# Image patch embedding, rotary attention and top-4 mixture-of-experts block with residuals

A Trainium2 kernel in raw Bass, and a series of changes to it. Each change is traced through the code, then its result is given.

The kernel embeds 64 images into 1024 tokens in 8 tiles, runs attention with layer norms and a router, and then an 8-expert feed-forward whose products are split into high and low parts. Vector, Scalar and Pool walk one list of stages, `order`; PE walks `pe_order`, a slightly rearranged copy, and after the first 8 steps these four run `loop` for the remaining expert blocks. Most PSUM results outside the expert blocks pass through four ring banks: `put` gives each job its bank and its release counts, `claim` makes PE wait for earlier releases, and `arrived` and `taken` make readers and later users wait. In an expert block, PE fills gate and up, Vector and Scalar form the activation, Scalar and Pool split it into `ah` and `al`, and PE's `down` runs three steps behind. Counting semaphores order all of this, each wait naming the count it needs.

## The inputs

The reference program's inputs, by name, type and shape:

~~~text
x: float32 [64, 3, 64, 64]
L0_tok_W: float32 [256, 768]
L0_tok_b: float32 [256]
L0_tok_pos_emb: float32 [16, 256]
L0_attn_w_in: float32 [768, 256]
L0_attn_w_out: float32 [256, 256]
L0_attn_ln_gamma: float32 [256]
L0_attn_ln_beta: float32 [256]
L0_ffn_router_weight: float32 [8, 256]
L0_ffn_router_bias: float32 [8]
L0_ffn_gate_up_proj: float32 [8, 1024, 256]
L0_ffn_gate_up_proj_bias: float32 [8, 1024]
L0_ffn_down_proj: float32 [8, 256, 512]
L0_ffn_down_proj_bias: float32 [8, 256]
~~~

## The kernel

This version passes the check below. Parts that the changes do not touch are left out, as marked.

~~~python
from contextlib import ExitStack
import numpy as np
import concourse.bass as bass
from concourse import mybir
P = 128
ALU = mybir.AluOpType
ACT = mybir.ActivationFunctionType
AX = mybir.AxisListType.X
F32 = mybir.dt.float32
F32R = mybir.dt.float32r
BF16 = mybir.dt.bfloat16
IMAGES, CH, IMG, PS = 64, 3, 64, 16
GRID = IMG // PS
SEQ = GRID * GRID
TOK = IMAGES * SEQ
NT = TOK // P
HALF = TOK // 2
TPH = NT // 2
D = 256
DK = D // P
FEAT = CH * PS * PS
FK = FEAT // P
HEADS, DH = 16, 16
SCALE = 1.0 / 4.0
EXPERTS, INNER, TOPK = 8, 512, 4
IC = INNER // P
ALPHA, LIMIT = 1.702, 7.0
EPS = 1e-5
QKV = 5 * D
GU = DK * 2 * INNER
WCOLS = GU + IC * D
WROW = WCOLS + 2 * IC
PIECE = 512
PIECES = WCOLS // PIECE
GU_PIECES = GU // PIECE
C_ID, C_MASK, C_EVEN, C_ODD, C_COS, C_SIN, C_TRI = 0, 128, 160, 161, 162, 178, 194
C_COLS = C_TRI + EXPERTS * EXPERTS
def stages():
    def chunk(half, c, what):
        return [(kind, (half, c)) for kind in what]
    def values(half):
        return [("v", t) for t in range(half * TPH, half * TPH + TPH)]
    qq, kk = ("q", "qs"), ("k", "ks")
    order = [("tok", 0), ("tok", 1), ("norm1", 0), ("tok", 2), ("wsplit", 0), ("norm1", 1), ("x1T", 0), ("tok", 3),
             ("norm1", 2), ("x1T", 1), ("tok", 4), ("norm1", 3), ("x1T", 2), ("x1T", 3), ("wsplit", 1), ("tok", 5)]
    for c in range(DK):
        order += chunk(0, c, qq + kk)
    order += values(0)
    while_scores = {0: [("norm1", 4), ("norm1", 5)], 1: [("norm1", 6)], 2: [("norm1", 7)]}
    while_weights = {0: [("x1T", 4), ("tok", 6)], 1: [("x1T", 5), ("tok", 7), ("x1T", 6)],
                     2: [("x1T", 7)] + chunk(1, 0, qq), 3: chunk(1, 1, qq) + chunk(1, 0, kk) + chunk(1, 1, kk),
                     4: values(1), 5: [("split", 0), ("split", 1)], 6: [("split", 2), ("lgT", 0)],
                     7: [("cTf", 0), ("cT", 0), ("split", 5)]}
    before_mix = {5: [("logits", 0)], 6: [("split", 3), ("split", 4)]}
    for t in range(NT):
        if t == NT - 1:
            order += [("router", 0)]
        order += [("scores", t)]
        if t >= 2:
            order += [("spread3", t - 2)]
        if t >= 1:
            order += [("yT", t - 1)]
        order += while_scores.get(t, [])
        if t >= 2:
            order += [("norm3", t - 2)]
        order += [("mask", t)]
        if t >= 2:
            order += [("x2T", t - 2)]
        order += while_weights.get(t, [])
        if t >= 1:
            order += [("proj", t - 1)]
        order += [("den", t)] + before_mix.get(t, [])
        if t >= 1:
            order += [("norm2", t - 1)]
        order += [("mix", t)]
    last = NT - 1
    order += [("spread3", last - 1), ("step", 0), ("yT", last), ("norm3", last - 1), ("x2T", last - 1), ("proj", last),
              ("norm2", last), ("step", 1), ("spread3", last), ("norm3", last), ("step", 2), ("x2T", last),
              ("step", 3), ("logits", 1), ("step", 4), ("lgT", 1), ("router", 1), ("cTf", 1), ("cT", 1),
              ("step", 5), ("share1", 0), ("step", 6), ("step", 7)]
    return order
def tensor_stages(order):
    for late, step in (([("x2T", NT - 1)], 3), ([("cTf", 1), ("cT", 1)], 5)):
        order = [s for s in order if s not in late]
        at = order.index(("step", step)) + 1
        order = order[:at] + late + order[at:]
    return order
RELEASES = {"tok": 1, "x1T": 1, "q": 2, "qs": 1, "k": 2, "ks": 1, "v": 1, "yT": 1, "proj": 1, "x2T": 1, "logits": 1,
            "lgT": 1, "cT": 1, "cTf": 1, "mix": 4, "out": 1}
RING = 4
LAG = 3
def build(nc, A_x, A_wtok, A_tokb, A_pos, A_wqkv, A_wo, A_gamma, A_beta, A_rw, A_rb, A_wffn, A_bdown, A_const,
          A_sel, out):
    order = stages()
    pe_order = tensor_stages(order)
    sums = [s for s in order if s[0] in ("qs", "ks")]
    jobs = [s for s in pe_order if s[0] in RELEASES]
    overlapped = {s for s in pe_order[pe_order.index(("step", 0)):] if s[0] in RELEASES}
    outputs = [("out", t) for t in range(NT)]
    number = {job: n for n, job in enumerate(jobs + outputs)}
    place, through, before, total = {}, {}, {}, [0] * RING
    turn = 0
    def put(job, used):
        place[job] = used
        before[job] = {b: total[b] for b in used}
        for b in used:
            total[b] += RELEASES[job[0]] // len(used)
        through[job] = {b: total[b] for b in used}
    for job in jobs:
        if job[0] == "mix":
            put(job, [0, 1, 2, 3])
        elif job in overlapped:
            put(job, [RING - 1])
        else:
            put(job, [turn % RING])
            turn += 1
    experts_from = list(total)
    for job in outputs:
        put(job, [2 if job[1] < TPH else job[1] % RING])
    with ExitStack() as ctx:
        def sb(name, shape, dt=F32):
            return ctx.enter_context(nc.sbuf_tensor(name, shape, dt))
        def sem(name):
            return ctx.enter_context(nc.semaphore(name))
        banks = [ctx.enter_context(nc.psum_tensor(f"bank{i}", [P, 512], F32)) for i in range(RING)]
        scores = ctx.enter_context(nc.psum_tensor("scores", [P, 4, 512], F32))
# ... lines 127 to 188 left out
        above, equal = (a[:, 0:TPH * EXPERTS * EXPERTS] for a in (pos, tokb))
        rank = sb("rank", [P, NT, EXPERTS])
        comb = sb("comb", [P, NT, EXPERTS])
        rest = sb("rest", [P, NT, EXPERTS])
        parts = sb("parts", [P, NT, 3, EXPERTS], BF16)
        cT = sb("cT", [P, TOK], BF16)
        flat_x1 = x1[0:EXPERTS].rearrange("p t n -> p (t n)")
        cTf = [flat_x1[:, 0:HALF], flat_x1[:, 3 * HALF:4 * HALF]]
        lgT = [flat_x1[:, HALF:2 * HALF], flat_x1[:, 2 * HALF:3 * HALF]]
        wtok_in, const_in, rows_in, wqkv_in, small_in = (sem(n) for n in ("wtok_in", "const_in", "rows_in",
                                                                         "wqkv_in", "small_in"))
        patch_in = [sem(f"patch_in{i}") for i in range(4)]
        raw_in = [sem(f"raw_in{i}") for i in range(2)]
        ready = sem("ring_ready")
        free = [sem(f"ring_free{i}") for i in range(RING)]
        chain, pchain, cz_ready = sem("dve_chain"), sem("pool_chain"), sem("cz_ready")
        wqh_ready, rwh_ready, rwl_ready = sem("wqh_ready"), sem("rwh_ready"), sem("rwl_ready")
        wql_ready = [sem(f"wql_ready{i}") for i in range(DK)]
        share_ready, zeroed = sem("share_ready"), sem("zeroed")
        identb_ready = sem("identb_ready")
        var_ready = [sem(f"var_ready{i}") for i in range(3)]
        rstd_ready = [sem(f"rstd_ready{i}") for i in range(3)]
        x1_ready, xhi_ready, x2_ready, x2hi_ready = sem("x1_ready"), sem("xhi_ready"), sem("x2_ready"), sem("x2hi_ready")
        roped = sem("roped")
        scored, exped, p_ready, den_ready = sem("scored"), sem("exped"), sem("p_ready"), sem("den_ready")
        plain_ready, zn_ready, h1_ready = sem("plain_ready"), sem("zn_ready"), sem("h1_ready")
        lsub_ready, ex_ready = sem("lsub_ready"), sem("ex_ready")
        comb_ready, parts_ready = sem("comb_ready"), sem("parts_ready")
# ... lines 217 to 221 left out
        def bank(job):
            return banks[place[job][0]]
        def arrived(eng, job):
            eng.wait_ge(ready, number[job] + 1)
        def freed(job):
            return free[place[job][0]]
        def taken(eng, job):
            for b in place[job]:
                eng.wait_ge(free[b], through[job][b])
        block = ctx.enter_context(nc.Block())
        @block.sync
        def _(sp):
            sp.dma_start(wtok, A_wtok.rearrange("p (c k) n -> p c k n", c=DK)).then_inc(wtok_in, 16)
            sp.dma_start(patches[:, 0], A_x[0]).then_inc(patch_in[0], 16)
            sp.dma_start(patches[:, 1], A_x[1]).then_inc(patch_in[1], 16)
            sp.dma_start(pos[:], A_pos).then_inc(rows_in, 16)
            sp.dma_start(tokb[:], A_tokb.partition_broadcast(P)).then_inc(rows_in, 16)
            sp.dma_start(const[:], A_const).then_inc(const_in, 16)
            sp.dma_start(patches[:, 2], A_x[2]).then_inc(patch_in[2], 16)
            sp.dma_start(raw[1][:, 0:DK * QKV], A_wqkv).then_inc(wqkv_in, 16)
            sp.dma_start(patches[:, 3], A_x[3]).then_inc(patch_in[3], 16)
            for dst, src in ((rw, A_rw), (gamma, A_gamma.partition_broadcast(P)), (beta, A_beta.partition_broadcast(P)),
                             (rb, A_rb.partition_broadcast(P)), (wo, A_wo), (bdown, A_bdown), (sel, A_sel)):
                sp.dma_start(dst[:], src).then_inc(small_in, 16)
            for t in range(4, NT):
                arrived(sp, ("tok", t - 4))
                sp.dma_start(patches[:, t % 4], A_x[t]).then_inc(patch_in[t % 4], 16)
            arrived(sp, ("tok", NT - 1))
            sp.dma_start(raw[0][:], A_wffn[0]).then_inc(raw_in[0], 16)
            for k in range(DK):
                sp.wait_ge(wql_ready[k], 1)
            sp.wait_ge(scored, TPH)
            sp.dma_start(raw[1][:], A_wffn[1]).then_inc(raw_in[1], 16)
            with sp.Fori(1, EXPERTS // 2) as it:
                for i in range(2):
                    sp.wait_ge(wlo_ready, it * (2 * PIECES) + (i - 1) * PIECES)
                    sp.dma_start(raw[i][:], A_wffn[bass.ds(it * 2 + i, 1)].rearrange("e p n -> (e p) n"))\
                        .then_inc(raw_in[i], 16)
            for t in range(NT):
                taken(sp, ("out", t))
                sp.dma_start(out[t * P:(t + 1) * P, :], h[:, t]).then_inc(out_done, 16)
            sp.wait_ge(out_done, 16 * NT)
        PER = 2 * 2 * IC
        LAST = EXPERTS // 2 - 1
        FIRST = sum(kind == "step" for kind, _ in order)
        def loop(eng, step, output):
            with eng.Fori(0, LAST) as it:
                for p in range(FIRST, FIRST + PER):
                    step(it, p)
            for p in range(FIRST, PER + IC):
                step(LAST, p)
                if p >= PER:
                    output(p - PER)
            for t in range(IC, NT):
                output(t)
        def no_output(t):
            pass
        def beyond(it, p):
            return isinstance(it, int) and (it == LAST and p >= PER or it == 0 and p < 0)
        def begins(it, p, slots):
            return isinstance(it, int) and it == 0 and p < slots
        def split_piece(it, p):
            k = p % (2 * IC) - 2
            if k < 0 or isinstance(it, int) and it == LAST and p >= 2 * IC:
                return None
            return it * 2 + p // (2 * IC) + 1, (p // (2 * IC) + 1) % 2, k
        @block.tensor
        def _(pe):
            def claim(job):
                for b in place[job]:
                    if before[job][b]:
                        pe.wait_ge(free[b], before[job][b])
            def split_product(dst, wh, wl, xhi, xlo, first, last):
                nc.tensor.matmul(dst, wh, xhi, start=first, stop=False)
                nc.tensor.matmul(dst, wh, xlo, start=False, stop=False)
                return nc.tensor.matmul(dst, wl, xhi, start=False, stop=last)
            def gate_up(it, p):
# ... lines 299 to 304 left out
                for src, ps in ((0, gate_ps), (1, up_ps)):
                    if not begins(it, p, 2):
                        pe.wait_ge((gate_done, up_done)[src], it * PER + p - 1)
                    for c in range(DK):
                        col = c * 2 * INNER + src * INNER + m * P
# ... lines 310 to 313 left out
            def down(it, p):
                e, m, s = (p // (2 * IC)) % 2, p % IC, p % 4
                if p % (2 * IC) == 0:
                    n = (it * 2 + p // (2 * IC) + 1) * PIECES
                    pe.wait_ge(whi_ready, n)
                    pe.wait_ge(wlo_ready, n)
                if begins(it, p, 1):
                    pe.wait_ge(free[0], experts_from[0])
                    pe.wait_ge(free[1], experts_from[1])
                biased = m == 0 and begins(it, p, 2 * IC)
                if biased:
                    taken(pe, ("cTf", p // IC))
                pe.wait_ge(al_ready, it * PER + p + 1)
                for c in range(DK):
                    if m == 0 and not begins(it, p, 1):
                        pe.wait_ge(y_added, it * (PER // IC * DK) + (p // IC - 1) * DK + c + 1)
                    if biased:
                        nc.tensor.matmul(y_ps[c][:], bdown[:, c * P:(c + 1) * P], cTf[p // IC], start=True, stop=False)
                    col = GU + m * D + c * P
                    last = split_product(y_ps[c][:], whi[e][:, col:col + P], wlo[e][:, col:col + P],
                                         ah[:, s], al[:, s], m == 0 and not biased, m == IC - 1)
                last.then_inc(down_done, 1)
            def share(it, unit):
                half = unit % 2
                if not begins(it, unit, 2):
                    pe.wait_ge(a_done, it * PER + (unit - 1) * IC)
                nc.tensor.matmul(share_ps[half][:], sel[:, bass.ds(it * 2 + unit // 2, 1)].rearrange("p e n -> p (e n)"),
                                 cT[:, half * HALF:(half + 1) * HALF], start=True, stop=True).then_inc(share_ready, 1)
            def step(it, p):
                if not beyond(it, p):
                    gate_up(it, p)
                if p % IC == 2 and p > IC and not beyond(it, p + IC):
                    share(it, p // IC + 1)
                if not beyond(it, p - LAG):
                    down(it, p - LAG)
            def output(t):
                job = ("out", t)
                claim(job)
                if t == 0:
                    pe.wait_ge(a_done, EXPERTS * 2 * IC - IC)
                    pe.wait_ge(y_added, EXPERTS * 2 * DK - DK)
                if t == TPH:
                    pe.wait_ge(a_done, EXPERTS * 2 * IC)
                    pe.wait_ge(y_added, EXPERTS * 2 * DK)
                for c in range(DK):
                    last = nc.tensor.transpose(bank(job)[:, c * P:(c + 1) * P], yacc[:, c, t * P:(t + 1) * P], ident)
                last.then_inc(ready, 1)
            for kind, at in pe_order:
                job = (kind, at)
                if kind in RELEASES:
                    claim(job)
                if kind == "tok":
                    if at == 0:
                        pe.wait_ge(wtok_in, 16)
                    pe.wait_ge(patch_in[at % 4], 16 * (at // 4 + 1))
                    for k in range(FK):
                        last = nc.tensor.matmul(bank(job)[:, 0:D], patches[:, at % 4, k, :], wtok[:, k // 3, k % 3, :],
                                                start=(k == 0), stop=(k == FK - 1))
                    last.then_inc(ready, 1)
                elif kind in ("x1T", "x2T", "yT"):
                    if kind == "x1T":
                        pe.wait_ge(x1_ready, at + 1)
                        src = x1[:, at]
                        if at == 0:
                            pe.wait_ge(const_in, 16)
                    elif kind == "x2T":
                        pe.wait_ge(x2_ready, at + 1)
# ... lines 381 to 408 left out
                elif kind == "scores":
                    half, i0 = at // TPH, at % TPH * P
                    if at % TPH == 0:
                        for c in range(DK):
                            taken(pe, ("q", (half, c)))
                            taken(pe, ("k", (half, c)))
                        pe.wait_ge(roped, 4 * (half + 1))
                    if at >= 1:
                        pe.wait_ge(exped, at)
                    left, right = (kr, qn[half]), (qz[half], kz[half])
                    for kind_col, l, r in zip((0, 128), left, right):
                        for c in range(DK):
                            for j in range(4):
                                for i in range(4):
                                    rows = slice(32 * i, 32 * i + 32)
                                    cols = slice(i0 + 32 * j, i0 + 32 * j + 32)
                                    col = kind_col + c * 64
                                    last = nc.tensor.matmul(scores[32 * j:32 * j + 32, i, col:col + 64],
                                                            l[rows, c, cols], r[rows, c, :, cols],
                                                            start=True, stop=True)
                    last.then_inc(scored, 1)
                elif kind == "mix":
                    pe.wait_ge(p_ready, at + 1)
                    taken(pe, ("v", at))
                    for i in range(4):
                        for cs in range(4):
                            head = (cs // 2) * 8 + i * 2 + cs % 2
                            for j in range(4):
                                rows = slice(32 * j, 32 * j + 32)
# ... lines 438 to 443 left out
                elif kind == "proj":
                    if at == 0:
                        pe.wait_ge(small_in, 16 * 7)
                    taken(pe, ("yT", at))
                    for c in range(DK):
# ... lines 449 to 480 left out
                                                   comb[:, at * TPH + i], ident)
                    last.then_inc(ready, 1)
                elif kind == "share1":
                    taken(pe, ("cT", 1))
                    pe.wait_ge(free[3], experts_from[3])
                    share(0, 1)
                elif kind == "step":
                    if at == 0:
                        pe.wait_ge(exped, NT)
                        taken(pe, ("cT", 0))
                        pe.wait_ge(cz_ready, 1)
                        pe.wait_ge(free[2], experts_from[2])
                        share(0, 0)
                    if at == IC:
                        for t in range(TPH, NT):
                            taken(pe, ("x2T", t))
                    step(0, at)
            loop(pe, step, output)
        @block.scalar
        def _(act_eng):
            def split_high(slot, k):
                nc.scalar.copy(whi[slot][:, k * PIECE:(k + 1) * PIECE],
                               raw[slot][:, k * PIECE:(k + 1) * PIECE]).then_inc(whi_ready, 1)
            def step(it, p):
                n, s = it * PER + p, p % 2
                if not beyond(it, p):
                    act_eng.wait_ge(gate_done, n + 1)
                    if not begins(it, p, 2):
                        act_eng.wait_ge(s_done, n - 1)
                    nc.scalar.activation(tanh[:, s], gate[:, s], ACT.Tanh, scale=ALPHA / 2).then_inc(tanh_done, 1)
                if not beyond(it, p - 1):
                    act_eng.wait_ge(a_done, n)
                    if not begins(it, p - 1, 4):
                        act_eng.wait_ge(down_done, n - 4)
                    nc.scalar.copy(ah[:, (p - 1) % 4], act[:, 1 - s]).then_inc(ah_ready, 1)
                piece = split_piece(it, p)
                if piece:
                    expert, slot, k = piece
                    if k == 0:
                        act_eng.wait_ge(raw_in[slot], (it + (p // (2 * IC) + 1) // 2) * 16 + 16)
                        if not begins(it, p, 2 * IC):
                            act_eng.wait_ge(gu_ready, (expert - 1) * (2 * IC * 2))
                    if k == GU_PIECES and not begins(it, p, 2 * IC):
                        act_eng.wait_ge(down_done, (expert - 1) * (2 * IC))
                    split_high(slot, k)
            for kind, at in order:
                job = (kind, at)
                if kind == "wsplit":
                    if at == 0:
                        act_eng.wait_ge(wqkv_in, 16)
                    nc.scalar.copy(wqh[:, at], raw[1][:, at * QKV:(at + 1) * QKV]).then_inc(wqh_ready, 1)
                elif kind in ("x1T", "x2T"):
                    arrived(act_eng, job)
                    nc.scalar.copy(xh[:, :, at * P:(at + 1) * P],
                                   bank(job)[:, 0:D].rearrange("p (c n) -> p c n", c=DK))\
                        .then_inc(xhi_ready if kind == "x1T" else x2hi_ready, 1)
                elif kind == "q":
                    half, c = at
                    arrived(act_eng, job)
                    nc.scalar.copy(qn[half][:, c], bank(job)[:]).then_inc(freed(job), 1)
                elif kind == "k":
                    half, c = at
# ... lines 543 to 574 left out
                elif kind == "logits":
                    arrived(act_eng, job)
                    nc.scalar.copy(lgT[at], bank(job)[0:EXPERTS, :]).then_inc(freed(job), 1)
                elif kind == "router":
                    act_eng.wait_ge(lsub_ready, at + 1)
                    tiles = slice(at * TPH, (at + 1) * TPH)
                    nc.scalar.activation(ex[:, tiles], ex[:, tiles], ACT.Exp).then_inc(ex_ready, 1)
                elif kind == "cTf":
                    arrived(act_eng, job)
                    nc.scalar.copy(cTf[at], bank(job)[0:EXPERTS, :]).then_inc(freed(job), 1)
                elif kind == "cT":
                    arrived(act_eng, job)
# ... lines 587 to 593 left out
        def _(pool):
            links = [0]
            def link(ins):
                links[0] += 1
                ins.then_inc(pchain, 1)
                pool.wait_ge(pchain, links[0])
            def split_low(slot, k):
                cols = slice(k * PIECE, (k + 1) * PIECE)
                nc.gpsimd.tensor_tensor(wlo[slot][:, cols], raw[slot][:, cols], whi[slot][:, cols].bitcast(F32),
                                        ALU.subtract).then_inc(wlo_ready, 1)
            def split_bias(slot):
                nc.gpsimd.tensor_tensor(bias[slot][:], raw[slot][:, WCOLS:WROW], offset[:], ALU.add)\
                    .then_inc(bias_ready, 1)
            def root(i, t):
                pool.wait_ge(var_ready[i], t + 1)
                nc.gpsimd.tensor_tensor(rstd[:, i, t], ve[:, i, t], power[:], ALU.pow).then_inc(rstd_ready[i], 1)
            def step(it, p):
                n = it * PER + p
                piece = split_piece(it, p)
                if piece:
                    expert, slot, k = piece
                    pool.wait_ge(whi_ready, expert * PIECES + k + 1)
                    if k == 0:
                        if not begins(it, p, 2 * IC):
                            pool.wait_ge(up_done, (expert - 1) * (2 * IC))
                        split_bias(slot)
                    split_low(slot, k)
                if not beyond(it, p - 1):
                    pool.wait_ge(ah_ready, n)
                    nc.gpsimd.tensor_tensor(al[:, (p - 1) % 4], act[:, (p - 1) % 2], ah[:, (p - 1) % 4].bitcast(F32),
                                            ALU.subtract).then_inc(al_ready, 1)
            nc.gpsimd.memset(power[:], -0.5)
            nc.gpsimd.memset(offset[:, 0:IC], 0.0)
            link(nc.gpsimd.memset(offset[:, IC:2 * IC], 1.0))
            nc.gpsimd.memset(cT[:], 0.0).then_inc(cz_ready, 1)
            for kind, at in order:
                if kind == "tok":
                    root(0, at)
                elif kind == "wsplit" and at == 0:
                    pool.wait_ge(wqh_ready, at + 1)
                    nc.gpsimd.tensor_tensor(wql[:, at], raw[1][:, at * QKV:(at + 1) * QKV], wqh[:, at].bitcast(F32),
                                            ALU.subtract).then_inc(wql_ready[at], 1)
                elif kind in ("qs", "ks"):
                    half, c = at
# ... lines 638 to 640 left out
                    if half and kind == "ks" and c == 0:
                        pool.wait_ge(scored, TPH)
                    if kind == "qs":
                        link(nc.gpsimd.tensor_tensor(ropec[:, b], ropec[:, b], ropes[:, b], ALU.add))
# ... lines 645 to 647 left out
                    else:
                        nc.gpsimd.tensor_tensor(kr[:, c], ropec[:, b], ropes[:, b], ALU.add).then_inc(roped, 1)
                elif kind == "mask":
                    pool.wait_ge(exped, at + 1)
                    if at == 0:
                        pool.wait_ge(const_in, 16)
                    plain = e_sb[:, at % 2, :, 1].rearrange("p i (g n) -> p i g n", n=32)
                    same = const[:, C_MASK:C_MASK + 32].unsqueeze(1).unsqueeze(1).broadcast_to([P, 4, 4, 32])
                    nc.gpsimd.tensor_tensor(plain, plain, same, ALU.mult).then_inc(plain_ready, 1)
                elif kind == "proj":
                    root(1, at)
                elif kind == "norm2":
                    pool.wait_ge(zn_ready, at + 1)
                    link(nc.gpsimd.tensor_tensor(z[:, at % 2], z[:, at % 2], gamma[:], ALU.mult))
                    link(nc.gpsimd.tensor_tensor(z[:, at % 2], z[:, at % 2], beta[:], ALU.add))
                    nc.gpsimd.tensor_tensor(h[:, at], h[:, at], z[:, at % 2], ALU.add).then_inc(h1_ready, 1)
                elif kind == "spread3":
                    root(2, at)
                elif kind == "split":
                    if at == 0:
                        pool.wait_ge(rwh_ready, 1)
                        nc.gpsimd.tensor_tensor(rwl[:], rw[:], rwh[:].bitcast(F32), ALU.subtract)\
                            .then_inc(rwl_ready, 1)
                        pool.wait_ge(raw_in[0], 16)
                        split_bias(0)
                    pool.wait_ge(whi_ready, at + 1)
                    split_low(0, at)
                elif kind == "step":
                    if at == 0:
                        pool.wait_ge(scored, NT)
                        nc.gpsimd.memset(yacc[:], 0.0).then_inc(zeroed, 1)
                    step(0, at)
            loop(pool, step, no_output)
        @block.vector
        def _(dve):
            links = [0]
            def link(ins):
                links[0] += 1
                ins.then_inc(chain, 1)
                dve.wait_ge(chain, links[0])
            def spread(i, t, src):
                link(nc.vector.bn_stats(stat[:, i, t], src))
                link(nc.vector.bn_aggr(mv[:, i, t], stat[:, i, t]))
                nc.vector.tensor_scalar(ve[:, i, t], mv[:, i, t, 1:2], EPS, None, ALU.add).then_inc(var_ready[i], 1)
            def normal(i, t, dst, src):
                dve.wait_ge(rstd_ready[i], t + 1)
                return nc.vector.tensor_scalar(dst, src, mv[:, i, t, 0:1], rstd[:, i, t], ALU.subtract, ALU.mult)
            def table(col):
                return const[:, col:col + SEQ].unsqueeze(1).broadcast_to([P, HALF // SEQ, SEQ])
            def route(at):
# ... lines 698 to 702 left out
                nc.vector.tensor_tensor(x, l, m.unsqueeze(2).broadcast_to([P, TPH, EXPERTS]),
                                        ALU.subtract).then_inc(lsub_ready, 1)
                grid = [P, TPH, EXPERTS, EXPERTS]
                other, own = l.unsqueeze(2).broadcast_to(grid), l.unsqueeze(3).broadcast_to(grid)
# ... lines 707 to 728 left out
            def add_up(it, unit):
                half = unit % 2
                n = it * (PER // IC) + unit
                dve.wait_ge(down_done, n * IC + IC)
                if begins(it, unit, 1):
                    dve.wait_ge(zeroed, 1)
                else:
                    dve.wait_ge(y_added, n * DK)
                for c in range(DK):
                    dst = yacc[:, c, half * HALF:(half + 1) * HALF]
                    nc.vector.tensor_tensor(dst, y_ps[c][:], dst, ALU.add).then_inc(y_added, 1)
            def step(it, p):
                n, s, f = it * PER + p, p % 2, (p - 1) % 2
                if p % IC == LAG and not beyond(it, p - IC):
                    add_up(it, p // IC - 1)
                now, then = not beyond(it, p), not beyond(it, p - 1)
                b, m = bias[(p // (2 * IC)) % 2], p % IC
                if now:
                    if p % (2 * IC) == 0:
                        dve.wait_ge(bias_ready, it * 2 + p // (2 * IC) + 1)
                    dve.wait_ge(gu_ready, n * 2 + 1)
                    nc.vector.tensor_scalar(gate[:, s], gate_ps[s], b[:, m:m + 1], LIMIT, ALU.add, ALU.min)\
                        .then_inc(gate_done, 1)
                if then:
                    dve.wait_ge(s_done, n)
                    nc.vector.scalar_tensor_tensor(out=up[:, f], in0=up[:, f], scalar=1.0 - LIMIT, in1=gate[:, f],
                                                   op0=ALU.max, op1=ALU.mult).then_inc(m_done, 1)
                if now:
                    dve.wait_ge(gu_ready, n * 2 + 2)
                    if not begins(it, p, 2):
                        dve.wait_ge(a_done, n - 1)
                    nc.vector.tensor_scalar(up[:, s], up_ps[s], b[:, IC + m:IC + m + 1], LIMIT + 1, ALU.add,
                                            ALU.min).then_inc(up_done, 1)
                if then:
                    dve.wait_ge(m_done, n)
                    if not begins(it, p - 1, 2):
                        dve.wait_ge(al_ready, n - 2)
                    unit = (p - 1) // IC
                    dve.wait_ge(share_ready, it * (PER // IC) + unit + 1)
                    nc.vector.tensor_tensor(act[:, f], up[:, f], share_ps[unit % 2][:], ALU.mult).then_inc(a_done, 1)
                if now:
                    dve.wait_ge(tanh_done, n + 1)
                    nc.vector.scalar_tensor_tensor(out=gate[:, s], in0=tanh[:, s], scalar=1.0, in1=gate[:, s],
                                                   op0=ALU.add, op1=ALU.mult).then_inc(s_done, 1)
            def output(t):
                job = ("out", t)
                arrived(dve, job)
                nc.vector.tensor_tensor(h[:, t], bank(job)[:, 0:D], h[:, t], ALU.add).then_inc(freed(job), 1)
            dve.wait_ge(rows_in, 16 * 2)
            link(nc.vector.tensor_tensor(pos[:], pos[:], tokb[:], ALU.add))
            for kind, at in order:
# ... lines 780 to 787 left out
                elif kind == "wsplit" and at == 1:
                    dve.wait_ge(wqh_ready, at + 1)
                    nc.vector.tensor_tensor(wql[:, at], raw[1][:, at * QKV:(at + 1) * QKV], wqh[:, at].bitcast(F32),
                                            ALU.subtract).then_inc(wql_ready[at], 1)
                elif kind in ("x1T", "x2T"):
                    dve.wait_ge(xhi_ready if kind == "x1T" else x2hi_ready, at + 1)
                    cols = slice(at * P, (at + 1) * P)
                    nc.vector.tensor_tensor(xl[:, :, cols], bank(job)[:, 0:D].rearrange("p (c n) -> p c n", c=DK),
                                            xh[:, :, cols].bitcast(F32), ALU.subtract).then_inc(freed(job), 1)
                elif kind in ("q", "qs", "k", "ks"):
                    half, c = at
                    if kind == "q" and half == 0 and c == 0:
                        dve.wait_ge(const_in, 16)
                    arrived(dve, job)
                    if kind in "qk":
# ... lines 803 to 807 left out
                    nc.vector.tensor_tensor(dst.rearrange("p (b s) -> p b s", s=SEQ),
                                            bank(job)[:].rearrange("p (b s) -> p b s", s=SEQ),
                                            table(C_SIN if kind[1:] else C_COS), ALU.mult).then_inc(freed(job), 1)
                elif kind == "mask":
                    b = at % 2
# ... lines 813 to 870 left out
def constants():
# ... lines 872 to 881 left out
    c[:, C_COS:C_COS + SEQ] = np.tile(np.cos(args).T, (P // DH, 1))
    c[:, C_SIN:C_SIN + SEQ] = np.tile((np.sin(args) * sign).T, (P // DH, 1))
# ... lines 884 to 886 left out
def kernel(x, L0_tok_W, L0_tok_b, L0_tok_pos_emb, L0_attn_w_in, L0_attn_w_out, L0_attn_ln_gamma, L0_attn_ln_beta,
# ... lines 888 to 892 left out
    def rows(w, chunks):
        return w.reshape(chunks, P, -1).transpose(1, 0, 2)
# ... lines 895 to 912 left out
    arrays = {
        "x": x, "wtok": rows(np.asarray(L0_tok_W).T, FK), "tokb": np.asarray(L0_tok_b),
        "pos": np.tile(np.asarray(L0_tok_pos_emb), (P // SEQ, 1)), "wqkv": wqkv, "wo": rows(wo, DK), "gamma": np.asarray(L0_attn_ln_gamma),
# ... lines 916 to 921 left out
    args = [nc.dram_tensor(f"in_{n}", a.shape, mybir.dt.from_np(a.dtype), kind="ExternalInput").ap()
            for n, a in arrays.items()]
    out = nc.dram_tensor("out", [TOK, D], F32, kind="ExternalOutput").ap()
# ... lines 925 to 928 left out
~~~

## The check

Each version is built for the chip and then run in the instruction-level simulator with its race detector on. The run must end, and the outputs must be finite and agree with the reference within bounds. A version can fail by a data race (a PSUM bank conflict among them), a semaphore race, a deadlock, NaN or inf, wrong values, a read of memory that it has not written, or a refusal by the build. The simulator fills memory that was never written with NaN and refuses most reads of bytes that still belong to an earlier tile.

## Change 1, to the kernel above

~~~diff
--- before.py
+++ after.py
@@ -74,9 +74,9 @@
             order += [("norm2", t - 1)]
         order += [("mix", t)]
     last = NT - 1
-    order += [("spread3", last - 1), ("step", 0), ("yT", last), ("norm3", last - 1), ("x2T", last - 1), ("proj", last),
-              ("norm2", last), ("step", 1), ("spread3", last), ("norm3", last), ("step", 2), ("x2T", last),
-              ("step", 3), ("logits", 1), ("step", 4), ("lgT", 1), ("router", 1), ("cTf", 1), ("cT", 1),
+    order += [("spread3", last - 1), ("yT", last), ("norm3", last - 1), ("step", 0), ("proj", last),
+              ("x2T", last - 1), ("step", 1), ("norm2", last), ("step", 2), ("spread3", last), ("norm3", last),
+              ("step", 3), ("x2T", last), ("logits", 1), ("step", 4), ("lgT", 1), ("router", 1), ("cTf", 1), ("cT", 1),
               ("step", 5), ("share1", 0), ("step", 6), ("step", 7)]
     return order
 def tensor_stages(order):
~~~

The change reorders the tail of `stages`, moving `("yT", last)` and `("norm3", last - 1)` ahead of `("step", 0)` and shifting the last `proj`, `norm2`, `x2T` and `spread3` entries around the first steps. Two things are to be checked: whether each engine's waits in the new order depend only on work that can still be reached, and whether the bank `put` gives `("yT", last)` is released before expert matmuls write it.

Vector, Scalar and Pool walk `order`; in PE's copy only `cTf` 1 and `cT` 1 end up elsewhere, behind step 5. PE's step 0 waits for `exped` at 8, `("cT", 0)`, `cz_ready` and `free[2]`, all supplied by work ahead of it. `norm3` 6 follows `spread3` 6, where Pool runs `root(2, at)`, and stands before `x2T` 6. `proj` 7 stands before `x2T` 6 in both lists, so bank 3 is released before it is claimed again. `norm2` 7, `spread3` 7, `norm3` 7 and `x2T` 7 keep that sequence. PE's step 5 needs `gate_done` at 4 and `al_ready` at 3, from earlier steps. Each of these waits points backwards.

Before `("yT", last)` stand 64 turn-taking jobs: 8 `tok`, 8 `x1T`, 16 of `q`, `qs`, `k`, `ks`, 8 `v`, 7 `yT`, 7 `proj`, 6 `x2T` and 4 router jobs. It now precedes step 0, so `put(job, [turn % RING])` gives it bank 0. The later entries of `jobs` take `RING - 1`, so `experts_from[0]` ends with its release. `down(0, 0)`, in step 3, waits for `free[0]` at that count before writing.

Verdict: it passes the check.

Result: the version passed the check.

## Change 2, to the kernel above

~~~diff
--- before.py
+++ after.py
@@ -74,7 +74,7 @@
             order += [("norm2", t - 1)]
         order += [("mix", t)]
     last = NT - 1
-    order += [("spread3", last - 1), ("step", 0), ("yT", last), ("norm3", last - 1), ("x2T", last - 1), ("proj", last),
+    order += [("spread3", last - 1), ("norm3", last - 1), ("step", 0), ("yT", last), ("x2T", last - 1), ("proj", last),
               ("norm2", last), ("step", 1), ("spread3", last), ("norm3", last), ("step", 2), ("x2T", last),
               ("step", 3), ("logits", 1), ("step", 4), ("lgT", 1), ("router", 1), ("cTf", 1), ("cT", 1),
               ("step", 5), ("share1", 0), ("step", 6), ("step", 7)]
@@ -95,7 +95,7 @@
     pe_order = tensor_stages(order)
     sums = [s for s in order if s[0] in ("qs", "ks")]
     jobs = [s for s in pe_order if s[0] in RELEASES]
-    overlapped = {s for s in pe_order[pe_order.index(("step", 0)):] if s[0] in RELEASES}
+    shared = {p: {s for s in pe_order[pe_order.index(("step", p)):] if s[0] in RELEASES} for p in (0, LAG)}
     outputs = [("out", t) for t in range(NT)]
     number = {job: n for n, job in enumerate(jobs + outputs)}
     place, through, before, total = {}, {}, {}, [0] * RING
@@ -109,8 +109,11 @@
     for job in jobs:
         if job[0] == "mix":
             put(job, [0, 1, 2, 3])
-        elif job in overlapped:
+        elif job in shared[LAG]:
             put(job, [RING - 1])
+        elif job in shared[0]:
+            put(job, [(0, 1, RING - 1)[turn % 3]])
+            turn += 1
         else:
             put(job, [turn % RING])
             turn += 1
@@ -195,8 +198,8 @@
         flat_x1 = x1[0:EXPERTS].rearrange("p t n -> p (t n)")
         cTf = [flat_x1[:, 0:HALF], flat_x1[:, 3 * HALF:4 * HALF]]
         lgT = [flat_x1[:, HALF:2 * HALF], flat_x1[:, 2 * HALF:3 * HALF]]
-        wtok_in, const_in, rows_in, wqkv_in, small_in = (sem(n) for n in ("wtok_in", "const_in", "rows_in",
-                                                                         "wqkv_in", "small_in"))
+        const_in, rows_in, wqkv_in, small_in = (sem(n) for n in ("const_in", "rows_in", "wqkv_in", "small_in"))
+        wtok_in = [sem(f"wtok_in{c}") for c in range(DK)]
         patch_in = [sem(f"patch_in{i}") for i in range(4)]
         raw_in = [sem(f"raw_in{i}") for i in range(2)]
         ready = sem("ring_ready")
@@ -231,8 +234,9 @@
         block = ctx.enter_context(nc.Block())
         @block.sync
         def _(sp):
-            sp.dma_start(wtok, A_wtok.rearrange("p (c k) n -> p c k n", c=DK)).then_inc(wtok_in, 16)
             sp.dma_start(patches[:, 0], A_x[0]).then_inc(patch_in[0], 16)
+            for c in range(DK):
+                sp.dma_start(wtok[:, c], A_wtok[:, c * FK // DK:(c + 1) * FK // DK]).then_inc(wtok_in[c], 16)
             sp.dma_start(patches[:, 1], A_x[1]).then_inc(patch_in[1], 16)
             sp.dma_start(pos[:], A_pos).then_inc(rows_in, 16)
             sp.dma_start(tokb[:], A_tokb.partition_broadcast(P)).then_inc(rows_in, 16)
@@ -363,10 +367,10 @@
                 if kind in RELEASES:
                     claim(job)
                 if kind == "tok":
-                    if at == 0:
-                        pe.wait_ge(wtok_in, 16)
                     pe.wait_ge(patch_in[at % 4], 16 * (at // 4 + 1))
                     for k in range(FK):
+                        if at == 0 and k % (FK // DK) == 0:
+                            pe.wait_ge(wtok_in[k // (FK // DK)], 16)
                         last = nc.tensor.matmul(bank(job)[:, 0:D], patches[:, at % 4, k, :], wtok[:, k // 3, k % 3, :],
                                                 start=(k == 0), stop=(k == FK - 1))
                     last.then_inc(ready, 1)
@@ -487,14 +491,15 @@
                 elif kind == "step":
                     if at == 0:
                         pe.wait_ge(exped, NT)
+                    if at == IC:
+                        for t in range(TPH, NT):
+                            taken(pe, ("x2T", t))
+                    step(0, at)
+                    if at == 0:
                         taken(pe, ("cT", 0))
                         pe.wait_ge(cz_ready, 1)
                         pe.wait_ge(free[2], experts_from[2])
                         share(0, 0)
-                    if at == IC:
-                        for t in range(TPH, NT):
-                            taken(pe, ("x2T", t))
-                    step(0, at)
             loop(pe, step, output)
         @block.scalar
         def _(act_eng):
@@ -618,7 +623,7 @@
                             pool.wait_ge(up_done, (expert - 1) * (2 * IC))
                         split_bias(slot)
                     split_low(slot, k)
-                if not beyond(it, p - 1):
+                if not beyond(it, p - 1) and not beyond(it, p):
                     pool.wait_ge(ah_ready, n)
                     nc.gpsimd.tensor_tensor(al[:, (p - 1) % 4], act[:, (p - 1) % 2], ah[:, (p - 1) % 4].bitcast(F32),
                                             ALU.subtract).then_inc(al_ready, 1)
@@ -766,6 +771,10 @@
                     unit = (p - 1) // IC
                     dve.wait_ge(share_ready, it * (PER // IC) + unit + 1)
                     nc.vector.tensor_tensor(act[:, f], up[:, f], share_ps[unit % 2][:], ALU.mult).then_inc(a_done, 1)
+                if then and not now and it == LAST:
+                    dve.wait_ge(ah_ready, n)
+                    nc.vector.tensor_tensor(al[:, (p - 1) % 4], act[:, f], ah[:, (p - 1) % 4].bitcast(F32),
+                                            ALU.subtract).then_inc(al_ready, 1)
                 if now:
                     dve.wait_ge(tanh_done, n + 1)
                     nc.vector.scalar_tensor_tensor(out=gate[:, s], in0=tanh[:, s], scalar=1.0, in1=gate[:, s],
~~~

The change reorders the tail, spreads ring jobs between steps 0 and `LAG` over three banks, splits the `wtok` load, issues `share(0, 0)` after `step(0, 0)`, and moves the final `al` subtraction to Vector. Two things are to be checked: whether every count of `al_ready` that `down` awaits implies the matching `al` slot is written, and whether banks 0 and 1 are released before `down` first writes `y_ps`.

Blocks are numbered 0 to 63. Pool now skips its subtraction when `beyond(it, p)` holds, so it increments `al_ready` 63 times, for blocks 0 to 62. Vector makes one more, for block 63, in `step(3, 16)`. Before it, Vector has waited for `al_ready` at `n - 2` = 62 and `ah_ready` at 64. Scalar's last copy waits for `a_done` at 64 and `down_done` at 60. None of these needs Pool's subtraction for block 62.

With the count at 62, the next increment may be Pool's for block 62 or Vector's for block 63; the Trainium skill, "Trainium Architecture — The Big Picture", states that engines synchronize only through semaphores. PE's `down(3, 14)` waits for 48 + 14 + 1 = 63 and reads slot 14 % 4 = 2, which can still hold block 58.

At the banks, `turn` is 64, so `yT` 7, `x2T` 6 and `proj` 7 get banks 1, 3 and 0. `down(0, 0)` waits for `experts_from` on banks 0 and 1, which counts `proj` 7 and `yT` 7. The fault is the count of 63, which either engine can complete.

Verdict: it fails with a semaphore race.

Result: the version failed with a semaphore race.

~~~text
SemaphoreRace: DVE (I-4466) increments semaphore 161:al_ready from 63 to 64 and is not ordered after PE (I-2493)'s wait for it >= 63, which can be met by Pool (I-3325) (incremented it to 63) and also by this update: on hardware the wait may pass after either.
~~~

## Change 3, to the kernel above

~~~diff
--- before.py
+++ after.py
@@ -74,7 +74,7 @@
             order += [("norm2", t - 1)]
         order += [("mix", t)]
     last = NT - 1
-    order += [("spread3", last - 1), ("step", 0), ("yT", last), ("norm3", last - 1), ("x2T", last - 1), ("proj", last),
+    order += [("spread3", last - 1), ("norm3", last - 1), ("step", 0), ("yT", last), ("x2T", last - 1), ("proj", last),
               ("norm2", last), ("step", 1), ("spread3", last), ("norm3", last), ("step", 2), ("x2T", last),
               ("step", 3), ("logits", 1), ("step", 4), ("lgT", 1), ("router", 1), ("cTf", 1), ("cT", 1),
               ("step", 5), ("share1", 0), ("step", 6), ("step", 7)]
@@ -95,7 +95,7 @@
     pe_order = tensor_stages(order)
     sums = [s for s in order if s[0] in ("qs", "ks")]
     jobs = [s for s in pe_order if s[0] in RELEASES]
-    overlapped = {s for s in pe_order[pe_order.index(("step", 0)):] if s[0] in RELEASES}
+    shared = {p: {s for s in pe_order[pe_order.index(("step", p)):] if s[0] in RELEASES} for p in (0, LAG)}
     outputs = [("out", t) for t in range(NT)]
     number = {job: n for n, job in enumerate(jobs + outputs)}
     place, through, before, total = {}, {}, {}, [0] * RING
@@ -109,8 +109,11 @@
     for job in jobs:
         if job[0] == "mix":
             put(job, [0, 1, 2, 3])
-        elif job in overlapped:
+        elif job in shared[LAG]:
             put(job, [RING - 1])
+        elif job in shared[0]:
+            put(job, [(0, 1, RING - 1)[turn % 3]])
+            turn += 1
         else:
             put(job, [turn % RING])
             turn += 1
@@ -195,8 +198,8 @@
         flat_x1 = x1[0:EXPERTS].rearrange("p t n -> p (t n)")
         cTf = [flat_x1[:, 0:HALF], flat_x1[:, 3 * HALF:4 * HALF]]
         lgT = [flat_x1[:, HALF:2 * HALF], flat_x1[:, 2 * HALF:3 * HALF]]
-        wtok_in, const_in, rows_in, wqkv_in, small_in = (sem(n) for n in ("wtok_in", "const_in", "rows_in",
-                                                                         "wqkv_in", "small_in"))
+        const_in, rows_in, wqkv_in, small_in = (sem(n) for n in ("const_in", "rows_in", "wqkv_in", "small_in"))
+        wtok_in = [sem(f"wtok_in{c}") for c in range(DK)]
         patch_in = [sem(f"patch_in{i}") for i in range(4)]
         raw_in = [sem(f"raw_in{i}") for i in range(2)]
         ready = sem("ring_ready")
@@ -204,7 +207,7 @@
         chain, pchain, cz_ready = sem("dve_chain"), sem("pool_chain"), sem("cz_ready")
         wqh_ready, rwh_ready, rwl_ready = sem("wqh_ready"), sem("rwh_ready"), sem("rwl_ready")
         wql_ready = [sem(f"wql_ready{i}") for i in range(DK)]
-        share_ready, zeroed = sem("share_ready"), sem("zeroed")
+        share_ready, zeroed, last_al_ready = sem("share_ready"), sem("zeroed"), sem("last_al_ready")
         identb_ready = sem("identb_ready")
         var_ready = [sem(f"var_ready{i}") for i in range(3)]
         rstd_ready = [sem(f"rstd_ready{i}") for i in range(3)]
@@ -231,8 +234,9 @@
         block = ctx.enter_context(nc.Block())
         @block.sync
         def _(sp):
-            sp.dma_start(wtok, A_wtok.rearrange("p (c k) n -> p c k n", c=DK)).then_inc(wtok_in, 16)
             sp.dma_start(patches[:, 0], A_x[0]).then_inc(patch_in[0], 16)
+            for c in range(DK):
+                sp.dma_start(wtok[:, c], A_wtok[:, c * FK // DK:(c + 1) * FK // DK]).then_inc(wtok_in[c], 16)
             sp.dma_start(patches[:, 1], A_x[1]).then_inc(patch_in[1], 16)
             sp.dma_start(pos[:], A_pos).then_inc(rows_in, 16)
             sp.dma_start(tokb[:], A_tokb.partition_broadcast(P)).then_inc(rows_in, 16)
@@ -323,7 +327,10 @@
                 biased = m == 0 and begins(it, p, 2 * IC)
                 if biased:
                     taken(pe, ("cTf", p // IC))
-                pe.wait_ge(al_ready, it * PER + p + 1)
+                if beyond(it, p + 1):
+                    pe.wait_ge(last_al_ready, 1)
+                else:
+                    pe.wait_ge(al_ready, it * PER + p + 1)
                 for c in range(DK):
                     if m == 0 and not begins(it, p, 1):
                         pe.wait_ge(y_added, it * (PER // IC * DK) + (p // IC - 1) * DK + c + 1)
@@ -363,10 +370,10 @@
                 if kind in RELEASES:
                     claim(job)
                 if kind == "tok":
-                    if at == 0:
-                        pe.wait_ge(wtok_in, 16)
                     pe.wait_ge(patch_in[at % 4], 16 * (at // 4 + 1))
                     for k in range(FK):
+                        if at == 0 and k % (FK // DK) == 0:
+                            pe.wait_ge(wtok_in[k // (FK // DK)], 16)
                         last = nc.tensor.matmul(bank(job)[:, 0:D], patches[:, at % 4, k, :], wtok[:, k // 3, k % 3, :],
                                                 start=(k == 0), stop=(k == FK - 1))
                     last.then_inc(ready, 1)
@@ -487,14 +494,15 @@
                 elif kind == "step":
                     if at == 0:
                         pe.wait_ge(exped, NT)
+                    if at == IC:
+                        for t in range(TPH, NT):
+                            taken(pe, ("x2T", t))
+                    step(0, at)
+                    if at == 0:
                         taken(pe, ("cT", 0))
                         pe.wait_ge(cz_ready, 1)
                         pe.wait_ge(free[2], experts_from[2])
                         share(0, 0)
-                    if at == IC:
-                        for t in range(TPH, NT):
-                            taken(pe, ("x2T", t))
-                    step(0, at)
             loop(pe, step, output)
         @block.scalar
         def _(act_eng):
@@ -618,7 +626,7 @@
                             pool.wait_ge(up_done, (expert - 1) * (2 * IC))
                         split_bias(slot)
                     split_low(slot, k)
-                if not beyond(it, p - 1):
+                if not beyond(it, p - 1) and not beyond(it, p):
                     pool.wait_ge(ah_ready, n)
                     nc.gpsimd.tensor_tensor(al[:, (p - 1) % 4], act[:, (p - 1) % 2], ah[:, (p - 1) % 4].bitcast(F32),
                                             ALU.subtract).then_inc(al_ready, 1)
@@ -766,6 +774,10 @@
                     unit = (p - 1) // IC
                     dve.wait_ge(share_ready, it * (PER // IC) + unit + 1)
                     nc.vector.tensor_tensor(act[:, f], up[:, f], share_ps[unit % 2][:], ALU.mult).then_inc(a_done, 1)
+                if then and not now and it == LAST:
+                    dve.wait_ge(ah_ready, n)
+                    nc.vector.tensor_tensor(al[:, (p - 1) % 4], act[:, f], ah[:, (p - 1) % 4].bitcast(F32),
+                                            ALU.subtract).then_inc(last_al_ready, 1)
                 if now:
                     dve.wait_ge(tanh_done, n + 1)
                     nc.vector.scalar_tensor_tensor(out=gate[:, s], in0=tanh[:, s], scalar=1.0, in1=gate[:, s],
~~~

The change reorders the tail, spreads ring jobs between steps 0 and `LAG` over three banks, splits the `wtok` load, delays `share(0, 0)`, and moves the final `al` subtraction to Vector under `last_al_ready`. Two things are to be checked: whether ring jobs placed in banks 0 and 1 are released before `down` writes `y_ps`, and whether `down` awaits, for each `al` slot, the semaphore its writer increments.

On PE's list, `yT` 7, `x2T` 6 and `proj` 7 stand between steps 0 and 3; `x2T` 7 and the rest of `jobs` behind it are in `shared[LAG]` and stay in bank 3. `turn` is 64 there, so `(0, 1, RING - 1)[turn % 3]` gives banks 1, 3 and 0. `experts_from` is copied after these jobs are put, so entries 0 and 1 include `proj` 7 and `yT` 7. `down(0, 0)`, in step 3, waits for `free[0]` and `free[1]` at those counts before its first write. Bank 2 receives none of the three, so `share(0, 0)` behind step 0 still finds it released, and Vector first needs `share_ready` in step 1.

Pool subtracts for blocks 0 to 62 and is the only engine raising `al_ready`, to 63. `down` waits there for n + 1 up to block 62, and Vector for at most 64 - 2 = 62. Block 63 is written by Vector under `last_al_ready`, behind `ah_ready` at 64, which Scalar raises after waiting for `down_done` at 60, so block 59 has been read from that slot. Only `down(3, 15)` has `beyond(it, p + 1)` true, and it waits for that single increment. Each slot is read behind its own writer's count.

Verdict: it passes the check.

Result: the version passed the check.
